# A change to a kernel

A Trainium2 kernel in raw Bass. Each change is traced through the code before it is run; then its result is given, and at the end why.

## The inputs

From the reference program:

~~~python
kernel_name = 'mk_flamingo_gated_d1_seqx_r4_ec1fc5'
~~~

The reference program's inputs, by name, type and shape:

~~~text
x: float32 [32, 256, 256]
ctx_1024: float32 [32, 77, 256]
g_xattn: float32 [1]
g_ffn: float32 [1]
L0_xattn_ln_g: float32 [256]
L0_xattn_ln_b: float32 [256]
L0_xattn_w_in: float32 [1024, 256]
L0_xattn_wp_w1: float32 [128, 256]
L0_xattn_wp_b1: float32 [128]
L0_xattn_wp_ln_g: float32 [128]
L0_xattn_wp_ln_b: float32 [128]
L0_xattn_wp_w2: float32 [3, 128]
L0_xattn_wp_b2: float32 [3]
L0_xattn_w_out: float32 [256, 1024]
L0_xattn_b_out: float32 [256]
L0_ffn_Wq: float32 [256, 256]
L0_ffn_Wk: float32 [256, 256]
L0_ffn_Wv: float32 [256, 256]
L0_ffn_Wo: float32 [256, 256]
L0_ffn_Wff: float32 [256, 256]
~~~

## The kernel

This version passes the check below. Parts that the changes do not touch are left out, as marked.

~~~python
import concourse.bass as bass
from concourse import mybir
from contextlib import ExitStack
F32 = mybir.dt.float32
F16 = mybir.dt.float16
ALU = mybir.AluOpType
ACT = mybir.ActivationFunctionType
AX = mybir.AxisListType
P = 128
NB, NQ, DIM = 32, 256, 256
MK = 77
H, DH = 8, 128
FH, FD = 16, 16
# ... lines 14 to 17 left out
NPAIR = NB // 2
PR = 2 * NQ
PT = PR // P
# ... lines 21 to 29 left out
L2_EPS = 1e-12
# ... lines 31 to 35 left out
HM_TILES = [(0, 1), (2, 3), (4,)]
# ... lines 37 to 43 left out
def build(nc, x, ctx_in, g_x, g_f, ln_g, ln_b, w_in, w_inT, w1T, b1, wln_g, wln_b, w2T, b2, w_outT, b_out,
          wq, wk, wv, wo, woT, wff, out):
# ... lines 46 to 53 left out
    with ExitStack() as keep:
# ... lines 55 to 58 left out
        w = {
            "wT": pair("wT", [P, KT, HD]), "wN": pair("wN", [P, H, DIM]), "woutT": pair("woutT", [P, H, DIM]),
            "wq": pair("wq", [P, KT, DIM]), "wk": pair("wk", [P, KT, DIM]), "wv": pair("wv", [P, KT, DIM]),
# ... lines 62 to 69 left out
        with ExitStack() as first:
            setup_phase(nc, first, w, locals())
        with ExitStack() as second:
            main_phase(nc, second, w, x_rows, out_rows, rk_rows, kr_rows, sq_rows, fixed_rows, parts)
def setup_phase(nc, ctx, w, a):
# ... lines 75 to 80 left out
    def sem(name):
        return ctx.enter_context(nc.semaphore(name))
    full = {
        "wT": sb("s_wT", [P, KT, HD]), "wN": sb("s_wN", [P, H, DIM]), "woutT": sb("s_woutT", [P, H, DIM]),
        "wq": sb("s_wq", [P, KT, DIM]), "wk": sb("s_wk", [P, KT, DIM]), "wv": sb("s_wv", [P, KT, DIM]),
# ... lines 86 to 140 left out
    early, loaded = sem("s_early"), sem("s_loaded")
    x_loaded, c_loaded = [sem("s_xl0"), sem("s_xl1")], sem("s_cl")
    xvar_ready, xr_ready, xnm_ready = sem("s_xvr"), sem("s_xrr"), sem("s_xnr")
    z_ready, grammed, hm_ready = sem("s_zr"), sem("s_grammed"), sem("s_hmr")
    c_var, c_rstd, cnm_ready, cz_ready = sem("s_cvr"), sem("s_crr"), sem("s_cnr"), sem("s_czr")
    ct_turned, ct_full, ct_ready, zc_kept = sem("s_ctt"), sem("s_ctf"), sem("s_ctr"), sem("s_zck")
    f_ready, f_used, ksq_ready, rk_ready = sem("s_fr"), sem("s_fu"), sem("s_ksq"), sem("s_rk")
    kst_ready, kT_ready, kT_stored = sem("s_kstr"), sem("s_kTr"), sem("s_kTs")
    consts, step, turns = sem("s_consts"), sem("s_step"), sem("s_turns")
    pe_step, act_step, pool_step = sem("s_pe"), sem("s_act"), sem("s_pool")
    kr_pe, kr_act, kr_dve, member_ready, fixed_stored, fixed_ready = sem("s_krp"), sem("s_kra"), sem("s_krd"), sem("s_mem"), sem("s_fxs"), sem("s_fx")
    wT_half, wT_split, w_half, wof_half = sem("s_wTh"), sem("s_wTs"), sem("s_wh"), sem("s_wofh")
    LATER = ("wN", "wq", "wk", "wv", "woutT")
# ... lines 154 to 158 left out
    with nc.Block() as block:
        @block.sync
        def _(sp):
            def sp_wait(ready, value):
                sp.wait_ge(ready, value)
                sp.sem_inc(turns, 1)
# ... lines 165 to 173 left out
            def keep_c(i):
                sp_wait(ct_ready, i * CG + CG + START)
                for half in "hl":
                    sp.dma_start(w["zcT"][half][:, :, bass.ds(i * CSTEP, CSTEP)], cT[half][:]).then_inc(zc_kept, 16)
            for waited in (grammed, ct_full, ct_ready, f_used, zc_kept, ct_turned, rk_ready):
                sp.sem_inc(waited, START)
            with nc.allow_non_contiguous_dma(reason="columns of a few values"):
# ... lines 181 to 193 left out
                for name in ("wq", "wk", "wv"):
# ... lines 195 to 202 left out
                load(b2row[:], a["b2"].partition_broadcast(H))
                with sp.Fori(0, NG - 1) as i:
                    sp_wait(cz_ready, i + 1)
                    load_c(i + 1)
                    for half in range(2):
                        sp_wait(z_ready, i * 2 + half + 1)
# ... lines 209 to 224 left out
        def _(pool):
# ... lines 226 to 234 left out
            nc.gpsimd.affine_select(out=w["ident"][:], in_=w["ident"][:], compare_op=ALU.not_equal, fill=1.0,
                                    base=0, pattern=[[-1, P]], channel_multiplier=1).then_inc(consts, 1)
            nc.gpsimd.affine_select(out=offdiag[:], in_=offdiag[:], compare_op=ALU.not_equal, fill=0.0,
                                    base=0, pattern=[[-1, P]], channel_multiplier=1).then_inc(consts, 1)
# ... lines 239 to 244 left out
            for n, (rows, pattern, base, sign) in enumerate((
# ... lines 246 to 248 left out
                nc.gpsimd.affine_select(out=rows, in_=rows, compare_op=ALU.is_ge, fill=0.0, base=base, pattern=pattern,
# ... lines 250 to 261 left out
            def x_part(i, first=False):
                for half in range(2):
                    pool.wait_ge(xvar_ready, i * 2 + half + 1)
                    nc.gpsimd.tensor_tensor(xrs[:, half, :], xvar[:, half, :], mhalf[:, 0:XT], ALU.pow).then_inc(xr_ready, 1)
                    if half == 0 and not first:
# ... lines 267 to 269 left out
            x_part(0, first=True)
# ... lines 271 to 284 left out
        def _(dve):
            done = [0]
            def link(ins):
                done[0] += 1
                ins.then_inc(step, 1)
                dve.wait_ge(step, done[0])
            def tail_link(name, ins):
                link(ins)
                assert done[0] == DVE_TAIL[name]
# ... lines 294 to 322 left out
            def tiles(i, link, following):
# ... lines 324 to 348 left out
                dve.sem_inc(ksq_ready, 1)
                link(0, ratio_num(nc, ft))
                link(0, ratio_den(nc, ft))
                link(0, nc.vector.reciprocal(ft[:, 3, :, :], ft[:, 3, :, :]))
                nc.vector.tensor_tensor(kst[:, bass.ds(i * CG, CG), 1, :], ft[:, 2, :, :], ft[:, 3, :, :],
                                        ALU.mult).then_inc(kst_ready, 1)
            def straight(_, ins):
                link(ins)
# ... lines 357 to 368 left out
            before = done[0]
            with dve.Fori(0, NG - 1) as i:
                count = [0]
                def in_loop(_, ins):
                    count[0] += 1
                    ins.then_inc(step, 1)
                    dve.wait_ge(step, i * STEP_LINKS + before + count[0])
                tiles(i, in_loop, True)
                assert count[0] == STEP_LINKS
            done[0] = before + (NG - 1) * STEP_LINKS
            tiles(NG - 1, straight, False)
            assert done[0] == DVE_LOOPS
# ... lines 381 to 467 left out
            link(nc.vector.reciprocal(lg[:, 4:5], lg[:, 4:5]))
# ... lines 469 to 496 left out
        def _(act):
# ... lines 498 to 560 left out
            for n in range(NG // 2):
                act.wait_ge(pe_step, PE_TAIL[f"turned{n}"])
                steps = slice(2 * n, 2 * n + 2)
                nc.scalar.activation(rows[:, steps, 0:512], f_ps[0:2 * H, steps, :], ACT.Copy).then_inc(kT_ready, 1)
# ... lines 565 to 583 left out
        def _(pe):
# ... lines 585 to 588 left out
            def turn(i, t):
# ... lines 590 to 605 left out
            def tiles(i, following):
                for t in range(CG):
                    if t + 2 < CG:
                        turn(i, t + 2)
                    project(i, t)
                for half in range(2):
                    pe.wait_ge(z_ready, i * 2 + half + 1)
                    for t in range(XT):
                        if following and half == 1 and t == XT // 2:
                            turn(i + 1, 0)
                            turn(i + 1, 1)
# ... lines 617 to 620 left out
            turn(0, 0)
            turn(0, 1)
# ... lines 623 to 625 left out
            passed = [0]
            def reached(name, last):
                passed[0] += 1
                assert passed[0] == PE_TAIL[name]
# ... lines 630 to 747 left out
def products(nc, out, a, at, b, bt, first=True, last=True):
    nc.tensor.matmul(out, a["h"][at], b["h"][bt], start=first, stop=False)
    nc.tensor.matmul(out, a["h"][at], b["l"][bt], start=False, stop=False)
    return nc.tensor.matmul(out, a["l"][at], b["h"][bt], start=False, stop=last)
def moments(nc, link, k0, st, ft, scale=1.0):
# ... lines 753 to 762 left out
    link(k0 + 3, nc.vector.scalar_tensor_tensor(ft[:, 0, :, :], ft[:, 4, :, :], DH / 4.0, ft[:, 2, :, :],
                                                ALU.mult, ALU.add))
def row_moments(nc, link, k0, st, mv, tmp):
    me, qe, mo, qo = (st[:, :, j] for j in (1, 2, 4, 5))
    nc.vector.tensor_tensor(mv[:, :, 0], me, mo, ALU.add)
    nc.vector.tensor_tensor(tmp[:, :, 0], me, mo, ALU.subtract)
    link(k0, nc.vector.tensor_tensor(tmp[:, :, 1], qe, qo, ALU.add))
    nc.vector.tensor_scalar(mv[:, :, 0], mv[:, :, 0], 0.5, None, ALU.mult)
    link(k0 + 1, nc.vector.tensor_tensor(tmp[:, :, 0], tmp[:, :, 0], tmp[:, :, 0], ALU.mult))
    link(k0 + 2, nc.vector.scalar_tensor_tensor(tmp[:, :, 1], tmp[:, :, 0], DIM / 4.0, tmp[:, :, 1], ALU.mult, ALU.add))
def ratio_num(nc, ft):
    return nc.vector.tensor_scalar(ft[:, 2, :, :], ft[:, 1, :, :], 1.0, 2.0, ALU.min, ALU.mult)
def ratio_den(nc, ft):
    return nc.vector.tensor_scalar(ft[:, 3, :, :], ft[:, 1, :, :], 1.0, None, ALU.add)
WORK = 3
GROUPS = 2 * FH // 4
PG = 2
SC = 4
SCORES = 4 * GROUPS
PV_CREDIT, OT_CREDIT = GROUPS, 2
# ... lines 783 to 789 stand in the diff
V4.h G4 M9 V5.h P0 V4.l X7 V5.l G5 G4.h R1 S5 X8 fk0 G4.l M10 M11 P1 fk0.h ldy z G5.h X9 fk1 X10 G5.l S6 fk0.l d0
fk1.h M12 X11 M13 d1 E0 fk1.l X12 L0 R2 S7 X13 d2 d0.o M14 d3 m0.h d1.o m0.l m1.h S8 P2 M15 X14 m1.l X15 d4 d2.o M16
m2.h d3.o d5 m2.l m3.h S9 M17 y0 X16 R3 M18 X17 m3.l X18 d4.o d5.o m4.h M19 S10 m5.h m4.l zT0 X19 P3 m5.l M20 zT0.h
M21 S11 X20 y1 M22 E1 y0.o zT0.f L1 X21 M23 zT0.l X22 R4 zT1 y1.o X23 O0 ln1 zT1.h S12 zT1.f P4 O0. M24 lpow S13 fk2
M25 X24 R5 X25 ln2 P5 fk2.h S14 zT1.l zz0 fk2.l zz1 zz0.h M26 q0 zz1.h zz0.l X26 M27 q1 zz1.l X27 q0.o pk0 E2 M28 M29
X28 S15 pk1 q1.o pk0.h M30 X29 pq0 pk0.l X30 R6 M31 pq1 pk1.h L2 X31 pk1.l P6 pq0.h R7 pq1.h pq0.l P7 pq1.l O1 parts0
# ... lines 796 to 810 stand in the diff
    return group // 4, group % 4 // 2, group % 2
def half(score):
    group, i, e = score // 4, score % 4 // 2, score % 2
    return group, e, 2 * i, 2 * (4 * group + 2 * e + i)
def window(t, h, b2):
    return PAD * (2 * h + b2) + 127 + P * t - MK * h
def tile_heads(t):
    return [h for h in range(H) if MK * h < P * (t + 1) and MK * (h + 1) > P * t]
SQ_LOADS = [sum(len(tile_heads(t)) for t in part) for part in ((0, 1), (2, 3, 4))]
def main_phase(nc, ctx, w, x_rows, out_rows, rk_rows, kr_rows, sq_rows, fixed_rows, parts):
    def sb(name, shape, dt=F32):
        return ctx.enter_context(nc.sbuf_tensor(name, shape, dt))
    def ps(name, shape):
        return ctx.enter_context(nc.psum_tensor(name, shape, F32))
    def sem(name):
        return ctx.enter_context(nc.semaphore(name))
    def pair(name, shape):
        return {half: sb(name + half, shape, F16) for half in "hl"}
    xin, xTf = w["xin"], sb("xTf", [P, PR])
    norm = sb("norm", [P, PT, DIM])
# ... lines 831 to 834 left out
    aux, sqT, wqT = sb("aux", [P, 2, PT, H]), sb("sqT", [H, PR]), pair("wqT", [H, PR])
# ... lines 836 to 843 left out
    x2 = sb("x2", [P, PT, DIM])
    prob, vsp = sb("prob", [P, PG, KT, 4, NQ]), sb("vsp", [P, KT, 2 * VSTEP])
    nm, sums = sb("nm", [P, 2 * SCORES]), sb("sums", [P, 2 * SCORES])
    zb, junk = sb("zb", [P, PT, DIM]), sb("junk", [P, 2, DIM], mybir.dt.bfloat16)
    nrm, nrs, fac = sb("nrm", [P, 2, PT]), sb("nrs", [P, 2, PT]), sb("fac", [P, 5, PT])
    work = [ps(f"work{s}", [P, 512]) for s in range(WORK)]
    sc = [ps(f"score{s}", [P, 512]) for s in range(SC)]
    pvb = ps("attended", [P, 2, NQ])
    filled, drained = [sem(f"filled{s}") for s in range(WORK)], [sem(f"drained{s}") for s in range(WORK)]
    init, rk_in, kr_in, x_ready = sem("init"), sem("rk_in"), sem("kr_in"), w["x_ready"]
    rk_turned, rk_kept, rkc_ready, const_in = sem("rk_turned"), sem("rk_kept"), sem("rkc_ready"), sem("const_in")
    sq_stored, sq_in, wq_in, m_ready = sem("sq_stored"), [sem("sq_first"), sem("sq_rest")], sem("wq_in"), sem("m_ready")
    z_ready = sem("z_ready")
    qsq_ready, rq_ready, wqr_ready, sq_ready = sem("qsq"), sem("rq_ready"), sem("wqr_ready"), sem("sq_ready")
    v2_ready, r2_ready, zz_ready = sem("v2_ready"), sem("r2_ready"), sem("zz_ready")
    hi_ready = [sem("hi_first"), sem("hi_ready")]
    parts_stored, x2_in, y_in = [sem("parts_first"), sem("parts_second")], sem("x2_in"), sem("y_in")
    stack_in = [sem(f"stack{g}") for g in range(4)]
    sc_ready, max_ready, exp_done = sem("sc_ready"), sem("max_ready"), sem("exp_done")
# ... lines 863 to 869 stand in the diff
    def used_by(name, turn):
        k = A_INDEX[name]
        return turn * WORK_USES[k % WORK] + k // WORK
    def uses(name, pair):
        return used_by(name, pair + lead(name))
    def latest(names):
        last = {}
        for name in sorted(names, key=A_INDEX.get):
            last[A_INDEX[name] % WORK] = name
        return last.items()
    def wait_filled(eng, pair, *names):
        for s, name in latest(names):
            eng.wait_ge(filled[s], uses(name, pair) + 1)
    def wait_drained(eng, pair, *names):
        for s, name in latest(names):
            eng.wait_ge(drained[s], uses(name, pair) + 1)
    def wait_free(eng, name, pair):
        eng.wait_ge(drained[A_INDEX[name] % WORK], uses(name, pair))
    def fill(ins, name):
        ins.then_inc(filled[A_INDEX[name] % WORK], 1)
    def drain(ins, name):
        ins.then_inc(drained[A_INDEX[name] % WORK], 1)
    def key_cols(half, lo_h, hi_h):
        return fvp[half][:, 0:2 * H * PAD].rearrange("p (n c) -> p n c", c=PAD)[:, 2 * lo_h:2 * hi_h, 127:PAD]
    def emptied(e, half):
        kind, c = e[:-1], int(e[-1])
        if kind == "m":
            b2, tiles = c // 3, HM_TILES[c % 3]
            r, n = HM_ROWS[tiles[0]], len(tiles)
            return (mT[half][0:r, b2, tiles[0]:tiles[-1] + 1, :],
                    md[0:r, c % 2, 0:n * 2 * P].rearrange("p (t n) -> p t n", n=2 * P), MS)
        bk = bank(e)
        if kind == "fk":
            lo_h, hi_h = HEAD_PARTS[c]
            return (key_cols(half, lo_h, hi_h),
                    bk[:, 0:(hi_h - lo_h) * PM].rearrange("p (n m) -> p n m", m=MK), FV / WS)
        if kind == "G":
            lo_h, hi_h = HEAD_PARTS[c % 3]
            return (G[half][:, c // 3, :].rearrange("p (b n) -> p b n", b=2)[:, :, lo_h * MK:hi_h * MK],
                    bk[:, 0:(hi_h - lo_h) * PM].rearrange("p (b n) -> p b n", b=2), 1.0 / WS)
        if kind == "zz":
            return zzT[half][:, c, :], bk[:, :], 1.0
        return qk[kind[1]][half][:, c, :], bk[:, :], (1.0 / 16 if kind == "pq" else 1.0) / WS
    def value_tiles(e, half):
        b2, c = int(e[-1]) // 3, int(e[-1]) % 3
# ... lines 915 to 945 stand in the diff
            for waited in (*stack_in, ob_ready, vs_ready, stored):
                sp.sem_inc(waited, START)
            sp.sem_inc(sc_ready, SC_CREDIT)
            sp.sem_inc(exp_done, EXP_CREDIT)
            sp.sem_inc(pv_done, PV_CREDIT)
            sp.sem_inc(ot_done, OT_CREDIT)
            def sp_wait(ready, value):
                sp.wait_ge(ready, value)
                sp.sem_inc(turns, 1)
            def sp_wait_drained(pair, *names):
                for s, name in latest(names):
                    sp_wait(drained[s], uses(name, pair) + 1)
            def sp_wait_filled(pair, *names):
                for s, name in latest(names):
                    sp_wait(filled[s], uses(name, pair) + 1)
            def a_part(step, a):
                if step == "ldx":
                    if isinstance(a, int) and a == 0:
                        return
                    sp_wait(z_ready, a)
                    sp.dma_start(xin[:], x_rows[bass.ds(a * PR, PR), :].rearrange("(t p) d -> p t d", p=P)).then_inc(x_ready, 16)
                elif step == "ldy":
                    sp_wait(zz_ready, a)
                    sp_wait(x2_in, a * 16)
                    sp.dma_start(x2S[:], x_rows[bass.ds(a * PR, PR), :].rearrange("(t p) d -> p t d", p=P)).then_inc(y_in, 16)
                elif step == "aux":
                    sp_wait_drained(a, "a0")
                    for landed, loads in zip(sq_in, SQ_LOADS):
                        sp_wait(landed, a * loads * 16)
                    sp.dma_start(sq_rows, sqT[:]).then_inc(sq_stored, 16)
                elif step == "wq":
                    sp_wait_drained(a, "a1")
                    sp_wait_filled(a - 1, "y1")
# ... lines 979 to 981 left out
                elif step == "sqe":
                    sp_wait(sq_stored, a * 16 + 16)
                    sp_wait_drained(a - 1, "d5")
                    for t in range(HT):
                        for h in tile_heads(t):
                            lo, hi = max(MK * h, P * t) - P * t, min(MK * (h + 1) - P * t, HM_ROWS[t])
                            sp.dma_start(sqE[lo:hi, t, :], sq_rows[h, :].partition_broadcast(hi - lo)).then_inc(sq_in[t > 1], 16)
                elif step == "ldr":
                    sp_wait_filled(a - 1, "y1")
                    for n, half in enumerate("hl"):
                        sp.dma_start(Vp[half][KR_ROW:KR_ROW + H, :, HT - 1, :],
                                     kr_rows[n, bass.ds(2 * a, 2)].rearrange("b h o -> h b o")).then_inc(kr_in, 16)
                elif step in ("parts0", "parts1"):
                    c = int(step[-1])
                    sp_wait_drained(a, f"pq{c}", f"pk{c}")
                    for g in (c, 2 + c):
                        sp_wait(stack_in[g], a * 32 + START)
                    for n, x in enumerate("qk"):
                        for m, half in enumerate("hl"):
                            for copy in ((m, 2 + m), (2 * m, 2 * m + 1))[n]:
                                sp.dma_start(parts[n, 4 * c:4 * c + 4, :, copy].rearrange("q e d n -> (q e) d n"),
                                             qk[x][half][:, c, :]).then_inc(parts_stored[c], 16)
                elif step[:-1] == "back":
                    g = int(step[-1])
                    b2, t = g // 2, g % 2
                    cols = slice(b2 * NQ, (b2 + 1) * NQ)
                    if b2 == 0:
                        sp_wait(parts_stored[t], a * 128 + 128)
                    sp_wait(sc_ready, a * SCORES - (3 - g) * SCORES // 4 + SC_CREDIT)
                    for n, stack in enumerate((qstack, kstack)):
                        sp.dma_start(stack[:, 4 * t:4 * t + 4, cols],
                                     parts[n, 4 * t:4 * t + 4].rearrange("q e c d n -> (e c d) q n")[:, :, cols]).then_inc(stack_in[g], 16)
                elif step == "res":
                    sp_wait_drained(a, "y1")
                    sp_wait(ob_ready, a + START)
                    sp.dma_start(x2[:], x2S[:]).then_inc(x2_in, 16)
            def b_part(step, b):
                if step == "out":
                    sp_wait(ob_ready, b + 1 + START)
                    sp.dma_start(out_rows[bass.ds(b * PR, PR), :].rearrange("(t p) d -> p t d", p=P),
                                 zb[:]).then_inc(stored, 16)
            sp.dma_start(md[:, 0, 0:P], rk_rows[:, 0:(HT - 1) * P].rearrange("b (t p) -> t b p", p=P)).then_inc(rk_in, 16)
            sp.dma_start(md[0:NB, 1, 0:KR_ROW], rk_rows[:, (HT - 1) * P:HM]).then_inc(rk_in, 16)
            sp.wait_ge(w["kr_stored"], 64)
            for n, half in enumerate("hl"):
                for b2 in range(2):
                    sp.dma_start(Vp[half][ONE_ROW:ONE_ROW + 1, b2, HT - 1, :], fixed_rows[0, n:n + 1]).then_inc(const_in, 16)
                    sp.dma_start(mT[half][ONE_ROW:ONE_ROW + 1, b2, HT - 1, :], fixed_rows[1, n:n + 1]).then_inc(const_in, 16)
            run(sp, a_part, b_part)
            sp.wait_ge(stored, 16 * NPAIR + START)
        @block.tensor
        def _(pe):
            ident = w["ident"]
            def a_part(e, a):
                if e not in A_INDEX:
# ... lines 1037 to 1040 left out
                if kind in ("zT", "zz"):
                    pe.wait_ge(z_ready if kind == "zT" else zz_ready, a + 1)
# ... lines 1043 to 1065 left out
                elif kind == "V":
                    b2, tiles = c // 3, HM_TILES[c % 3]
                    if c == 0:
                        wait_drained(pe, a, "fk2")
                        if isinstance(a, int) and a == 0:
                            pe.wait_ge(init, 2)
                    for n, t in enumerate(tiles):
                        heads = tile_heads(t)
                        for h in heads:
                            last = products(nc, bk[:, n * DIM:(n + 1) * DIM],
                                            fvp, (ALL, slice(window(t, h, b2), window(t, h, b2) + P)),
                                            w["woutT"], (ALL, h), h == heads[0], h == heads[-1])
                elif kind == "d":
                    b2, tiles = c // 3, HM_TILES[c % 3]
                    if c == 0:
                        wait_drained(pe, a, "G5")
                    for n, t in enumerate(tiles):
                        r = HM_ROWS[t]
                        for k in range(KT):
                            last = products(nc, bk[0:r, n * 2 * P:(n + 1) * 2 * P],
                                            G, (ALL, k, slice(b2 * HM + t * P, b2 * HM + t * P + r)),
                                            xT, (ALL, k, slice(b2 * NQ, (b2 + 1) * NQ)), k == 0, k == KT - 1)
                elif kind == "a":
                    pe.wait_ge((sq_ready, wqr_ready)[c], a + 1)
                    for t in range(PT):
                        last = nc.tensor.transpose(bk[0:H, t * P:(t + 1) * P], aux[:, c, t, :], ident[:])
                elif kind == "y":
                    wait_drained(pe, a, f"V{3 * c + 2}")
                    pe.wait_ge(m_ready, a * 6 + 3 * c + 3)
                    if c == 0:
                        pe.wait_ge(kr_in, a * 32 + 32)
                        pe.wait_ge(wq_in, a * 32 + 32)
                        pe.wait_ge(const_in, 128)
                    for r in range(2):
                        for t in range(HT):
                            last = products(nc, bk[:, r * DIM:(r + 1) * DIM],
# ... lines 1102 to 1114 stand in the diff
                            last = products(nc, bk[:, r * DIM:(r + 1) * DIM],
                                            zzT, (ALL, k, slice((2 * c + r) * P, (2 * c + r + 1) * P)),
                                            w["wv"], (ALL, k), k == 0, k == KT - 1)
                fill(last, e)
                if e == "fk2" and isinstance(a, int) and a == 0:
                    pe.wait_ge(rk_in, 32)
                    nc.tensor.transpose(pvb[:, 0, 0:P], md[:, 0, 0:P], ident[:])
                    nc.tensor.transpose(pvb[0:KR_ROW, 0, P:P + NB], md[0:NB, 1, 0:KR_ROW], ident[0:NB, 0:NB]).then_inc(rk_turned, 1)
            def b_part(step, b):
                if step == "out":
                    return
                kind, n = step[0], int(step[1:].rstrip("."))
                if step.endswith("."):
                    return
                if kind == "S":
                    (b2, t, k), i = unit(n // 2), n % 2
                    if n % 4 == 0:
                        pe.wait_ge(stack_in[n // 4], b * 32 + 32 + START)
                    pe.wait_ge(exp_done, b * 2 * SCORES + 2 * last_use(2 * n + 1, SC, SCORES) + 2 + EXP_CREDIT)
                    for jj in range(2):
                        j = 4 * t + 2 * i + jj
                        for e in range(2):
                            rows = slice(64 * e, 64 * e + 64)
                            last = nc.tensor.matmul(sc[2 * i + e][:, jj * NQ:(jj + 1) * NQ],
                                                    kstack[rows, j, b2 * NQ + k * P:b2 * NQ + (k + 1) * P],
                                                    qstack[rows, j, b2 * NQ:(b2 + 1) * NQ], start=True, stop=True)
                    last.then_inc(sc_ready, 2)
                elif kind == "P":
                    b2, t, k = unit(n)
                    pe.wait_ge(vs_ready, b * GROUPS + n + 1 + START)
                    if n % 2 == 0:
                        pe.wait_ge(ot_done, b * 4 + n // 2 + OT_CREDIT)
                    for e in range(2):
                        for j in range(4):
                            last = nc.tensor.matmul(pvb[32 * j:32 * j + 32, t, :],
                                                    vsp[:, k, (4 * e + j) * 2 * FD:(4 * e + j + 1) * 2 * FD],
                                                    prob[:, n % PG, e, j, :], start=(e == 0 and k == 0),
                                                    stop=(e == 1 and k == KT - 1))
                    last.then_inc(pv_done, 1)
                elif kind == "O":
                    wait_free(pe, step, b)
                    pe.wait_ge(ot_done, b * 4 + 2 * (n // 2) + 2 + OT_CREDIT)
                    for k in range(2):
# ... lines 1158 to 1168 stand in the diff
            def a_part(e, a):
                e, _, part = e.partition(".")
                if e[:-1] == "zT" and part in ("h", "f"):
                    c, bk = int(e[-1]), bank(e)
                    if part == "h":
                        wait_filled(act, a, e)
                    else:
                        act.wait_ge(xT_ready, a * KT + c)
                    ins = nc.scalar.activation(xT["h"][:, c, :] if part == "h" else xTf[:], bk[:, :], ACT.Identity,
                                               scale=w["gcol"][:, c:c + 1], bias=w["bcol"][:, c:c + 1])
                    if part == "f":
                        drain(ins, e)
                elif e[0] == "V" and part == "h":
                    wait_filled(act, a, e)
                    act.wait_ge(rkc_ready, a + 1)
                    for dst, src, scale, _ in value_tiles(e, "h"):
                        last = nc.scalar.activation(dst, src, ACT.Copy, scale=scale)
                    last.then_inc(hi_ready[lead(e)], 1)
                elif e == "a0" and part == "v":
# ... lines 1188 to 1190 left out
                elif e == "a1" and part == "h":
                    wait_filled(act, a, e)
                    act.wait_ge(wq_in, a * 32)
                    nc.scalar.activation(wqT["h"][:], bank(e)[0:H, :], ACT.Copy, scale=MS).then_inc(hi_ready[lead(e)], 1)
                elif part == "h":
# ... lines 1196 to 1200 left out
                    if e[:-1] in ("pq", "pk"):
                        act.wait_ge(parts_stored[int(e[-1])], a * 128)
                    dst, src, scale = emptied(e, "h")
                    nc.scalar.activation(dst, src, ACT.Copy, scale=scale).then_inc(hi_ready[lead(e)], 1)
                    if e == "fk2" and isinstance(a, int) and a == 0:
# ... lines 1206 to 1210 left out
                elif e[:-1] == "pv" and part == "v":
                    c = int(e[-1])
                    wait_filled(act, a, e)
                    act.wait_ge(vs_ready, a * GROUPS + START)
                    drain(nc.scalar.activation(v[:, 2 * c:2 * c + 2, :], bank(e)[:, :].rearrange("p (t o) -> p t o", o=DIM),
                                               ACT.Copy, scale=VS / WS), e)
            def b_part(step, b):
# ... lines 1218 to 1220 left out
                if kind == "X":
                    g, e, j, u = half(n)
                    act.wait_ge(max_ready, b * SCORES + n + 1)
                    if n % 4 == 0:
                        act.wait_ge(pv_done, b * GROUPS + last_use(g, PG, GROUPS) + 1 + PV_CREDIT)
# ... lines 1226 to 1229 left out
                elif kind == "E":
                    act.wait_ge(pv_done, b * GROUPS + 2 * n + 2 + PV_CREDIT)
# ... lines 1232 to 1234 left out
                elif kind == "O" and step.endswith("."):
# ... lines 1236 to 1245 left out
                elif step == "F3":
                    act.wait_ge(fac_ready, b + 1)
                    for t in range(PT):
                        last = nc.scalar.activation(zb[:, t, :], zb[:, t, :], ACT.Gelu, scale=fac[:, 4, t:t + 1])
# ... lines 1250 to 1252 left out
        def _(pool):
# ... lines 1254 to 1258 left out
            def a_part(e, a):
                if e == "rk":
                    pool.wait_ge(rk_kept, 2)
                    wait_drained(pool, a - 1, "V5")
                    nc.gpsimd.tensor_copy(rkc[:, 0:HT - 1, :], rk_all[:, 0:HT - 1, bass.ds(2 * a, 2)])
                    nc.gpsimd.tensor_copy(rkc[0:KR_ROW, HT - 1, :], rk_all[0:KR_ROW, HT - 1, bass.ds(2 * a, 2)]).then_inc(rkc_ready, 1)
                elif e == "qpow":
# ... lines 1266 to 1268 left out
                elif e == "lpow":
                    pool.wait_ge(v2_ready, a + 1)
                    nc.gpsimd.tensor_tensor(l2r[:], l2v[:], w["mhalf"][:, 0:PT], ALU.pow).then_inc(r2_ready, 1)
            def b_part(step, b):
                if step == "F1":
                    wait_drained(pool, b, f"O{PT - 1}")
                    nc.gpsimd.tensor_tensor(nrs[:].rearrange("p j t -> p (j t)"), nrm[:].rearrange("p j t -> p (j t)"),
                                            w["phalf"][:, 0:2 * PT], ALU.pow).then_inc(nrm_ready, 1)
            run(pool, a_part, b_part)
        @block.vector
        def _(dve):
            def a_part(e, a):
                def link(k, ins):
                    ins.then_inc(a_step, 1)
                    dve.wait_ge(a_step, a * A_STEPS + k)
                full, e = e, e.split(".")[0]
                kind, c = e[:-1], e[-1]
                part = full[len(e) + 1:]
                if (e in A_INDEX or kind == "m") and part in ("", "h", "f"):
                    return
                if e == "z":
                    dve.wait_ge(x_ready, a * 16 + 16)
                    nc.vector.tensor_copy(st4[:], w["stats"][:, bass.ds(a * PT, PT), :]).then_inc(st_ready, 1)
                    dve.wait_ge(st_ready, a + 1)
                    if not (isinstance(a, int) and a < 2):
                        wait_filled(dve, a - 2, "zz1")
                    for t in range(PT):
                        last = nc.vector.tensor_scalar(norm[:, t, :], xin[:, t, :], st4[:, t, 0:1], st4[:, t, 1:2],
# ... lines 1297 to 1314 stand in the diff
                    if kind == "m":
                        ins.then_inc(m_ready, 1)
                    else:
                        drain(ins, e)
                elif kind == "zT" and part == "l":
                    wait_drained(dve, a, e)
                    nc.vector.tensor_tensor(xT["l"][:, int(c), :], xTf[:], xT["h"][:, int(c), :],
                                            ALU.subtract).then_inc(xT_ready, 1)
                elif kind == "q":
                    t, half = int(c) // 2, int(c) % 2
                    wait_filled(dve, a, e)
                    for h in range(4):
                        last = nc.vector.bn_stats(qst[:, t, 4 * half + h, :], bank(e)[:, h * DH:(h + 1) * DH])
                    drain(last, e)
                elif e == "qs1":
                    wait_drained(dve, a, f"q{2 * PT - 1}")
                    wait_filled(dve, a - 1, "a1")
                    moments(nc, link, 1, qst[:], qft, WS)
                    dve.sem_inc(qsq_ready, 1)
                    ratio_num(nc, qft)
                    link(5, ratio_den(nc, qft))
                    link(6, nc.vector.reciprocal(qft[:, 3, :, :], qft[:, 3, :, :]))
                    link(7, nc.vector.tensor_tensor(qft[:, 2, :, :], qft[:, 2, :, :], qft[:, 3, :, :], ALU.mult))
                    nc.vector.tensor_tensor(aux[:, 1, :, :], qft[:, 2, :, :], bc(w["wwv"][:].unsqueeze(1), [P, PT, H]),
                                            ALU.mult).then_inc(wqr_ready, 1)
                elif e == "qs2":
                    dve.wait_ge(rq_ready, a + 1)
                    wait_filled(dve, a - 1, "a0")
                    nc.vector.tensor_tensor(aux[:, 0, :, :], rq[:], bc(w["cvec"][:].unsqueeze(1), [P, PT, H]),
                                            ALU.mult).then_inc(sq_ready, 1)
                elif kind == "d":
                    c = int(c)
                    b2, tiles = c // 3, HM_TILES[c % 3]
# ... lines 1348 to 1355 left out
                    drain(nc.vector.tensor_tensor(
                        md[0:r, c % 2, 0:n * 2 * P].rearrange("p (t n) -> p t n", n=2 * P),
                        bank(e)[0:r, 0:n * 2 * P].rearrange("p (t n) -> p t n", n=2 * P),
                        sqE[0:r, tiles[0]:tiles[-1] + 1, b2 * NQ:(b2 + 1) * NQ], ALU.mult), e)
# ... lines 1360 to 1367 left out
                elif e == "ln1":
                    wait_drained(dve, a, "y1")
# ... lines 1370 to 1374 left out
                elif e == "ln2":
                    dve.wait_ge(r2_ready, a + 1)
                    if not (isinstance(a, int) and a == NPAIR - 1):
                        wait_filled(dve, a + 1, "zT1")
# ... lines 1379 to 1382 left out
            def b_part(step, b):
# ... lines 1384 to 1386 left out
                def link(k, ins):
                    ins.then_inc(b_step, 1)
                    dve.wait_ge(b_step, b * B_STEPS + k)
# ... lines 1390 to 1393 left out
                elif kind == "M":
                    dve.wait_ge(sc_ready, b * SCORES + n // 2 * 2 + 2 + SC_CREDIT)
                    u = half(n)[3]
                    nc.vector.tensor_reduce(nm[:, u:u + 2], sc[n % SC][:, :].rearrange("p (u q) -> p u q", q=NQ),
                                            AX.X, ALU.max, negate=True).then_inc(max_ready, 1)
                elif kind == "R":
                    b2, t, k = unit(n)
                    units = slice(8 * n, 8 * n + 8)
                    if n == 0 and isinstance(b, int) and b == 0:
                        dve.wait_ge(init, 3)
                    dve.wait_ge(exp_done, b * 2 * SCORES + 8 * n + 8 + EXP_CREDIT)
                    link(n + 1, nc.vector.reciprocal(sums[:, units], sums[:, units]))
                    if n == 0:
                        wait_drained(dve, b, "pv1")
                    dve.wait_ge(pv_done, b * GROUPS + n - 1 + PV_CREDIT)
                    src = v[:, 2 * b2 + k, t * P:(t + 1) * P].rearrange("p (j e d) -> p e j d", e=2, d=FD)
                    dst = vsp[:, k, :].rearrange("p (e x) -> p e x", x=VSTEP)[:, :, 0:4 * 2 * FD]
                    nc.vector.tensor_tensor(dst.rearrange("p e (j y) -> p e j y", y=2 * FD)[:, :, :, 0:FD], src,
                                            bc(sums[:, units].rearrange("p (e j) -> p e j", j=4).unsqueeze(3), [P, 2, 4, FD]),
# ... lines 1413 to 1424 stand in the diff
                    dve.wait_ge(x2_in, b * 16 + 16)
                    nc.vector.scalar_tensor_tensor(zb[:].rearrange("p t o -> p (t o)"), zb[:].rearrange("p t o -> p (t o)"),
                                                   w["tg"][:, 1:2], x2[:].rearrange("p t o -> p (t o)"),
                                                   ALU.mult, ALU.add).then_inc(ob_ready, 1)
            run(dve, a_part, b_part)
def kernel(**inputs):
    import numpy as np
    import concourse.bacc as bacc
    from concourse.bass_utils import run_bass_kernel_spmd
    def turned(name):
        return np.ascontiguousarray(np.asarray(inputs[name]).T)
    def given(name):
        return np.ascontiguousarray(np.asarray(inputs[name]))
    nc = bacc.Bacc("TRN2", target_bir_lowering=False, num_devices=1)
    arrays = {
        "x": given("x"), "ctx_in": given("ctx_1024"), "g_x": given("g_xattn"), "g_f": given("g_ffn"),
        "ln_g": given("L0_xattn_ln_g"), "ln_b": given("L0_xattn_ln_b"),
        "w_in": given("L0_xattn_w_in"), "w_inT": turned("L0_xattn_w_in"),
        "w1T": turned("L0_xattn_wp_w1"), "b1": given("L0_xattn_wp_b1"),
        "wln_g": given("L0_xattn_wp_ln_g"), "wln_b": given("L0_xattn_wp_ln_b"),
        "w2T": turned("L0_xattn_wp_w2"), "b2": given("L0_xattn_wp_b2"),
        "w_outT": turned("L0_xattn_w_out"), "b_out": given("L0_xattn_b_out"),
        "wq": given("L0_ffn_Wq"), "wk": given("L0_ffn_Wk"), "wv": given("L0_ffn_Wv"),
# ... lines 1448 to 1455 left out
~~~

## The check

Each version is built for the chip and then run in the instruction-level simulator with its race detector on. The run must end, and the outputs must be finite and agree with the reference within bounds. A version can fail by a data race, a semaphore race, a deadlock, NaN or inf, wrong values, a read of memory that it has not written, or a refusal by the build. The simulator fills memory that was never written with NaN and refuses most reads of bytes that still belong to an earlier tile. The race detector takes semaphore waits and drains, with what follows from them, as order. Queue order serves between TensorE's matmuls and transposes, except in the row-tile case below; on another engine it does not order a compute instruction's write after an earlier compute instruction's read, whatever the distance. It also counts as data races, when nothing orders them, two engines on one PSUM bank and 32-partition quadrant, reads included; two matmuls from different row tiles of one tiling mode into one bank and quadrant; and two Pool instructions in which different Q7 cores both read or both write the same 16 partitions, the cores being counted from each operand's start partition. A wait on an engine's compute instruction covers its earlier compute instructions. Most reads of SBUF or PSUM bytes last written under another tensor's name are refused, padding included.

## Change 1, to the kernel above

~~~diff
--- before.py
+++ after.py
@@ -783,7 +783,7 @@
 EXP_CREDIT = 2 * SCORES
 VSTEP = 4 * 2 * FD + FD
 SC_CREDIT = SCORES
-A_STEPS, B_STEPS = 11, GROUPS + 5
+A_STEPS, B_STEPS, F_STEPS = 11, GROUPS, 5
 ORDER = """
 rk V0 qs1 V1 V0.h V0.l S0 qpow V1.h G0 M0 G1 G0.h V1.l S1 X0 M1 G2 G1.h G0.l X1 G1.l a1 M2 G2.h S2 a1.h V2 G2.l X2
 a1.l G3 qs2 V2.h wq M3 a0 G3.h V2.l a0.v M4 V3 X3 aux M5 ldx G3.l X4 ldr R0 S3 V4 V3.h M6 X5 M7 V3.l sqe X6 S4 V5 M8
@@ -796,15 +796,45 @@
 parts1 E3 L3 O2 O1. O3 O2. q2 O3. back0 back1 q3 F1 q2.o pv0 q3.o F2 q4 pv0.v q5 q4.o F3 q6 q5.o q7 q6.o back2 back3
 pv1 q7.o F4 pv1.v out res
 """.split()
+HEAD = """
+fk0 +rk ldx +ldr fk1 +ldy fk0.h fk0.l fk1.h fk1.l z fk2 fk2.h zT0 +ldx fk2.l zT1 zT0.h zT0.f zT1.h zT0.l zT1.f zT1.l
+q0 q1 q0.o q2 q1.o q3 q2.o q4 q3.o q5 q4.o +z q6 q5.o q7 q6.o q7.o +G0 +V0 +qs1 +V1 +V0.h +qpow +V0.l +V1.h +G1 +G0.h
++V1.l +G1.h +G0.l +G2 +G1.l +a1 +G2.h +G2.l +a1.h +G3 +a1.l +G3.h +qs2 +a0 +G3.l +V2 +a0.v +V2.h +aux +V2.l +V3 +V4
++V3.h +sqe +V3.l +V5 +V4.h +G4 +V5.h +V4.l +G4.h +V5.l +G5 +G4.l +fk0 +G5.h +G5.l +fk1 +wq +fk0.h +fk0.l +d0 +fk1.h
++fk1.l +d1 +d0.o +d2 +d1.o +d3 +m0.h +m1.h +m0.l +m1.l +d4 +d2.o +d3.o +m2.h +d5 +m2.l +m3.h +y0 +d4.o +m3.l +m4.h
++d5.o +m4.l +m5.h +m5.l +y1 +y0.o +zT0 +y1.o +zT0.h +fk2 +ln1 +zT1 +fk2.h +zT1.h +zT0.f +lpow +zT0.l +ln2 +zT1.f
++fk2.l +zz0 +zT1.l +zz1 +zz0.h +q0 +zz1.h +zz0.l +zz1.l +q1 +q0.o +pk0 +q1.o +pk1 +pk0.h +pk0.l +pq0 +pk1.h +pk1.l
++pq1 +pq0.h +pq0.l +q2 +pq1.h +parts0 +q3 +q2.o +pq1.l +q4 +q3.o +pv0 +res +q4.o +parts1 +q5 +pv0.v +q6 +q5.o +q7
++q6.o +back0 +pv1 +q7.o +pv1.v +back1 +back2 +back3
+""".split()
+TAIL = """
+rk G0 S0 G0.h qs1 V0 V1 V0.h M0 qpow G0.l V0.l V1.h a1 S1 X0 G1 V1.l M1 G1.h G2 a1.h G1.l G2.h X1 V2 G2.l a1.l G3 V2.h
+S2 qs2 V2.l G3.h a0 M2 V3 a0.v M3 X2 aux G3.l ldy M4 X3 V4 wq M5 X4 R0 S3 X5 M6 sqe V3.h S4 M7 P0 V4.h V3.l X6 V4.l G4
+X7 M8 G5 V5 M9 G4.h S5 R1 G5.h V5.h G4.l P1 X8 G5.l ldr V5.l d0 X9 M10 M11 X10 S6 d1 M12 X11 M13 X12 S7 R2 d2 M14 X13
+d0.o E0 S8 d1.o m0.h d3 L0 m1.h m0.l X14 M15 P2 m1.l X15 d4 d2.o d3.o m2.h m2.l m3.h d5 M16 S9 M17 X16 y0 M18 X17 M19
+R3 X18 m3.l X19 d4.o d5.o P3 m4.h y0.o m5.h m4.l S10 E1 S11 m5.l R4 y1 L1 M20 M21 X20 M22 X21 M23 X22 O0 y1.o ln1 P4
+O0. S12 X23 M24 lpow S13 M25 X24 ln2 X25 M26 zz0 zz1 R5 zz0.h S14 M27 zz1.h P5 zz0.l X26 zz1.l X27 M28 pk0 M29 X28 R6
+S15 E2 pk1 pk0.h M30 X29 M31 pq0 pk0.l X30 L2 X31 P6 pk1.h R7 pq1 pq0.h pk1.l pq0.l P7 pq1.h parts0 pq1.l O1 E3 L3 O2
+O1. O3 O2. O3. pv0 F1 back2 pv1 pv0.v back0 F2 parts1 pv1.v F3 +S0 +S1 +M0 +M1 +M2 +X0 F4 back1 +X1 +M3 res +X2 +S2
+back3 +M4 +X3 out +M5 +X4 +S3 +R0 +M6 +X5 +M7 +X6 +S4 +P0 +M8 +X7 +M9 +X8 +S5 +R1 +M10 +P1 +X9 +M11 +X10 +S6 +M12 +E0
++X11 +M13 +L0 +X12 +S7 +M14 +X13 +R2 +X14 +M15 +S8 +P2 +M16 +X15 +M17 +X16 +S9 +R3 +M18 +P3 +X17 +M19 +X18 +S10 +M20
++E1 +X19 +M21 +X20 +S11 +R4 +L1 +X21 +M22 +M23 +X22 +S12 +P4 +M24 +X23 +M25 +X24 +S13 +M26 +X25 +R5 +X26 +M27 +S14 +P5
++M28 +X27 +M29 +X28 +S15 +O0 +M30 +X29 +R6 +X30 +O1 +M31 +E2 +X31 +L2 +P6 +O0. +R7 +P7 +O1. +E3 +L3 +O2 +O3 +O2. +O3.
++F1 +F2 +F3 +F4 +out
+""".split()
 CHUNKS = [s for s in ORDER if any(t.startswith(s + ".") for t in ORDER)]
 A_INDEX = {name: k for k, name in enumerate(CHUNKS)}
-FIRST_PROJECTION = min(("pq0", "pk0", "pv0"), key=A_INDEX.get)
 WORK_USES = [len(range(s, len(CHUNKS), WORK)) for s in range(WORK)]
 def lead(step):
     if step[0] in "SMXRPELOF" or step == "out":
         return 2
     return 0 if step.split(".")[0].rstrip("0123456789") in ("z", "zT", "fk", "q", "ldx") else 1
-HALVES = [[s[:-2] for s in ORDER if s.endswith(".h") and s[:2] != "zT" and lead(s) == n] for n in range(2)]
+def plain(token):
+    return token.lstrip("+")
+def halves(order, n):
+    return [s[:-2] for s in map(plain, order) if s.endswith(".h") and s[:2] != "zT" and lead(s) == n]
+def first_projection(order):
+    return next(s for s in map(plain, order) if s in ("pq0", "pk0", "pv0"))
 def last_use(n, slots, count):
     return n - slots if n >= slots else max(m for m in range(count) if m % slots == n % slots) - count
 def unit(group):
@@ -863,7 +893,7 @@
     vs_ready, pv_done, ot_done = sem("vs_ready"), sem("pv_done"), sem("ot_done")
     nrm_ready, fac_ready = sem("nrm_ready"), sem("fac_ready")
     gelu_ready, ob_ready, stored = sem("gelu_ready"), sem("ob_ready"), sem("stored")
-    a_step, b_step, turns = sem("a_step"), sem("b_step"), sem("turns")
+    a_step, b_step, f_step, turns = sem("a_step"), sem("b_step"), sem("f_step"), sem("turns")
     xT_ready, ot_half, st_ready = sem("xT_ready"), sem("ot_half"), sem("st_ready")
     def bank(name):
         return work[A_INDEX[name] % WORK]
@@ -915,31 +945,36 @@
         for n, t in enumerate(HM_TILES[c]):
             r = HM_ROWS[t]
             yield Vp[half][0:r, b2, t, :], bank(e)[0:r, n * DIM:(n + 1) * DIM], rkc[0:r, t, b2:b2 + 1], Vp["h"][0:r, b2, t, :]
+    running = {"order": ORDER}
     def run(eng, a_part, b_part, passed=None):
         def part_of(s, pair):
             (b_part if lead(s) == 2 else a_part)(s, pair)
-        def short_turn(t):
-            left_out = [[] for _ in range(WORK)]
-            def pass_slot(slot):
-                if passed and left_out[slot]:
-                    passed(left_out[slot], t)
-                    left_out[slot] = []
-            for s in ORDER:
-                if 0 <= t - lead(s) < NPAIR:
-                    if s in A_INDEX:
-                        pass_slot(A_INDEX[s] % WORK)
-                    part_of(s, t - lead(s))
-                elif s in A_INDEX:
-                    left_out[A_INDEX[s] % WORK].append(s)
+        def short_turns(first, order):
+            running["order"] = order
+            waiting = [[(first + n, s) for n in range(2) for s in CHUNKS[slot::WORK]] for slot in range(WORK)]
+            def pass_over(slot, upto=None):
+                left_out = []
+                while waiting[slot] and waiting[slot][0] != upto:
+                    t, s = waiting[slot].pop(0)
+                    assert not 0 <= t - lead(s) < NPAIR
+                    left_out.append((t, s))
+                if passed and left_out:
+                    passed(left_out)
+            for token in order:
+                s, t = plain(token), first + (token[0] == "+")
+                if s in A_INDEX:
+                    slot = A_INDEX[s] % WORK
+                    pass_over(slot, (t, s))
+                    waiting[slot].pop(0)
+                part_of(s, t - lead(s))
             for slot in range(WORK):
-                pass_slot(slot)
-        short_turn(0)
-        short_turn(1)
+                pass_over(slot)
+        short_turns(0, HEAD)
+        running["order"] = ORDER
         with eng.Fori(0, NPAIR - 2) as i:
             for s in ORDER:
                 part_of(s, i + 2 - lead(s))
-        short_turn(NPAIR)
-        short_turn(NPAIR + 1)
+        short_turns(NPAIR, TAIL)
     with nc.Block() as block:
         @block.sync
         def _(sp):
@@ -1102,13 +1137,13 @@
                                             mT, (slice(0, Y_ROWS[t]), c, t, slice(r * P, (r + 1) * P)),
                                             Vp, (slice(0, Y_ROWS[t]), c, t), t == 0, t == HT - 1)
                 elif kind in ("pq", "pk"):
-                    if e == FIRST_PROJECTION:
+                    if e == first_projection(running["order"]):
                         wait_drained(pe, a, "zz1")
                     for k in range(KT):
                         last = products(nc, bk[:, :], w["w" + kind[1]], (ALL, k, slice(c * P, (c + 1) * P)), zzT, (ALL, k),
                                         k == 0, k == KT - 1)
                 elif kind == "pv":
-                    if e == FIRST_PROJECTION:
+                    if e == first_projection(running["order"]):
                         wait_drained(pe, a, "zz1")
                     for r in range(2):
                         for k in range(KT):
@@ -1158,11 +1193,12 @@
                         last = products(nc, bank(step)[:, :], oT, (ALL, k, slice(n * P, (n + 1) * P)), w["wof"], (ALL, k),
                                         k == 0, k == 1)
                     fill(last, step)
-            def passed(steps, turn):
-                slot = A_INDEX[steps[0]] % WORK
-                pe.wait_ge(drained[slot], used_by(steps[0], turn))
-                pe.sem_inc(filled[slot], len(steps))
-                pe.sem_inc(drained[slot], len(steps))
+            def passed(left_out):
+                turn, step = left_out[0]
+                slot = A_INDEX[step] % WORK
+                pe.wait_ge(drained[slot], used_by(step, turn))
+                pe.sem_inc(filled[slot], len(left_out))
+                pe.sem_inc(drained[slot], len(left_out))
             run(pe, a_part, b_part, passed)
         @block.scalar
         def _(act):
@@ -1297,18 +1333,18 @@
                                                        ALU.subtract, ALU.mult)
                     last.then_inc(z_ready, 1)
                 elif kind == "V" and part == "l":
-                    done = HALVES[lead(e)]
+                    done = halves(running["order"], lead(e))
                     dve.wait_ge(hi_ready[lead(e)], a * len(done) + done.index(e) + 1)
                     for dst, src, scale, hi in value_tiles(e, "l"):
                         last = nc.vector.scalar_tensor_tensor(dst, src, scale, hi, ALU.mult, ALU.subtract)
                     drain(last, e)
                 elif e == "a1" and part == "l":
-                    done = HALVES[lead(e)]
+                    done = halves(running["order"], lead(e))
                     dve.wait_ge(hi_ready[lead(e)], a * len(done) + done.index(e) + 1)
                     drain(nc.vector.scalar_tensor_tensor(wqT["l"][:], bank(e)[0:H, :], MS, wqT["h"][:],
                                                          ALU.mult, ALU.subtract), e)
                 elif part == "l" and kind != "zT":
-                    done = HALVES[lead(e)]
+                    done = halves(running["order"], lead(e))
                     dve.wait_ge(hi_ready[lead(e)], a * len(done) + done.index(e) + 1)
                     dst, src, scale = emptied(e, "l")
                     ins = nc.vector.scalar_tensor_tensor(dst, src, scale, emptied(e, "h")[0], ALU.mult, ALU.subtract)
@@ -1413,12 +1449,14 @@
                                             ALU.mult).then_inc(vs_ready, 1)
                 elif step == "F2":
                     dve.wait_ge(nrm_ready, b + 1)
-                    base = GROUPS
-                    link(base + 1, nc.vector.tensor_scalar(fac[:, 0, :], nrs[:, 0, :], L2_EPS, None, ALU.max))
-                    link(base + 2, nc.vector.reciprocal(fac[:, 1, :], fac[:, 0, :]))
-                    link(base + 3, nc.vector.tensor_tensor(fac[:, 2, :], nrs[:, 1, :], fac[:, 1, :], ALU.mult))
-                    link(base + 4, nc.vector.tensor_scalar(fac[:, 2, :], fac[:, 2, :], L2_EPS, None, ALU.max))
-                    link(base + 5, nc.vector.reciprocal(fac[:, 3, :], fac[:, 2, :]))
+                    def fac_link(k, ins):
+                        ins.then_inc(f_step, 1)
+                        dve.wait_ge(f_step, b * F_STEPS + k)
+                    fac_link(1, nc.vector.tensor_scalar(fac[:, 0, :], nrs[:, 0, :], L2_EPS, None, ALU.max))
+                    fac_link(2, nc.vector.reciprocal(fac[:, 1, :], fac[:, 0, :]))
+                    fac_link(3, nc.vector.tensor_tensor(fac[:, 2, :], nrs[:, 1, :], fac[:, 1, :], ALU.mult))
+                    fac_link(4, nc.vector.tensor_scalar(fac[:, 2, :], fac[:, 2, :], L2_EPS, None, ALU.max))
+                    fac_link(5, nc.vector.reciprocal(fac[:, 3, :], fac[:, 2, :]))
                     nc.vector.tensor_tensor(fac[:, 4, :], fac[:, 1, :], fac[:, 3, :], ALU.mult).then_inc(fac_ready, 1)
                 elif step == "F4":
                     dve.wait_ge(gelu_ready, b + 1)
~~~

### Trace

1. Hunks in order.
 - Constants: `A_STEPS, B_STEPS, F_STEPS = 11, GROUPS, 5`, so the five F2 links leave `b_step`.
 - New token lists `HEAD` (turns 0 and 1, "+" marking turn 1) and `TAIL` (turns 16 and 17). `FIRST_PROJECTION` and `HALVES` become the functions `first_projection(order)` and `halves(order, n)`.
 - A new semaphore `f_step`.
 - `run`: two `short_turn` calls per end become one `short_turns` call; `running["order"]` names the list in force. Touched: the `filled` and `drained` counts of the three work banks.
 - PE: the `zz1` wait is chosen per order; `passed` takes (turn, step) pairs.
 - DVE: the three `.l` branches count `hi_ready` through `halves(running["order"], lead(e))`.
 - F2: `fac_link` counts on `f_step`.

2. Chunk indices. From `ORDER`, `CHUNKS` is V0 V1 G0 G1 G2 a1 V2 G3 a0 V3 V4 V5 G4 G5 fk0 fk1 d0 to d5 y0 zT0 y1 zT1 O0 fk2 zz0 zz1 q0 q1 pk0 pk1 pq0 pq1 O1 O2 O3 q2 q3 pv0 q4 q5 q6 q7 pv1, which is 47 names. Slots modulo 3:
 - slot 0: V0 G1 V2 V3 G4 fk1 d2 d5 y1 fk2 q0 pk1 O1 q2 q4 q7
 - slot 1: V1 G2 G3 V4 G5 d0 d3 y0 zT1 zz0 q1 pq0 O2 q3 q5 pv1
 - slot 2: G0 a1 a0 V5 fk0 d1 d4 zT0 O0 zz1 pk0 pq1 O3 pv0 q6

3. Does `HEAD` keep each slot's order, so that `assert not 0 <= t - lead(s) < NPAIR` holds? In turn 0 only lead 0 is live: slot 0 has fk1 fk2 q0 q2 q4 q7, slot 1 has zT1 q1 q3 q5, slot 2 has fk0 zT0 q6, and `HEAD` gives those sequences. In turn 1, slot 0 reads V0 G1 V2 V3 G4 fk1 d2 d5 y1 fk2 q0 pk1 q2 q4 q7. Slot 1 reads V1 G2 G3 V4 G5 d0 d3 y0 zT1 zz0 q1 pq0 q3 q5 pv1. Slot 2 reads G0 a1 a0 V5 fk0 d1 d4 zT0 zz1 pk0 pq1 pv0 q6. All match, and the passed-over names have lead 2, pair -1. The assert does not fire here.

4. The same for `TAIL`. Turn 16: slot 0 V0 G1 V2 V3 G4 d2 d5 y1 pk1 O1; slot 1 V1 G2 G3 V4 G5 d0 d3 y0 zz0 pq0 O2 pv1; slot 2 G0 a1 a0 V5 d1 d4 O0 zz1 pk0 pq1 O3 pv0. Turn 17 has O1, O2 and O0, O3. In order, so the builder accepts it on this point.

5. Do the early waits in `HEAD` get their counts? SP's `+ldr` does `sp_wait_filled(a - 1, "y1")` with a = 0: `used_by("y1", 0)` is 0 + 24 // 3 = 8, so the wait is for 9 on slot 0. PE reaches 9 on passing over d2, d5, y1 before `fk2`: V0 G1 V2 V3 G4 (5), fk1 (6), then three more. PE's `fk2` needs nothing from SP beyond `rk_in`, whose DMAs precede `run`. That wait is met by `pe.sem_inc(filled[slot], len(left_out))`.

6. `+z` with a = 1 rewrites `norm` without the a - 2 wait. Can PE still be transposing pair 0 out of it? DVE has already taken `q0.o`, whose `wait_filled(dve, a, e)` follows PE's zT matmuls, and a wait on an engine's compute instruction covers its earlier compute instructions. Ordered.

7. F2 on `f_step`: five increments per pair, waits `b * F_STEPS + k`; pair 0 waits for 1 to 5, pair 7 for 36 to 40, pair 15 for 76 to 80. `b_step` keeps the R links `n + 1` for n = 0 to 7, eight per pair, which is `GROUPS` = 2·16 // 4 = 8. The counts agree even when TAIL moves F2 of pair 14 relative to later R steps.

8. `halves`. The old list came from `ORDER`, where each `.h` occurs once: for lead 0 it was fk0, fk1, fk2, length 3. The new one is `[s[:-2] for s in map(plain, order) if s.endswith(".h") and s[:2] != "zT" and lead(s) == n]`. Is a name that stands twice in `HEAD` counted twice? `HEAD` has `fk0.h`, `fk1.h`, `fk2.h` and also `+fk0.h`, `+fk1.h`, `+fk2.h`. `plain` strips the sign, nothing removes duplicates, and `lead("fk0.h")` is 0. So `halves(HEAD, 0)` is [fk0, fk1, fk2, fk0, fk1, fk2], length 6.

9. The wait that uses it is `dve.wait_ge(hi_ready[lead(e)], a * len(done) + done.index(e) + 1)`.
 - Turn 0, a = 0: fk0.l waits for 1, fk1.l for 2, fk2.l for 3. ACT's `.then_inc(hi_ready[lead(e)], 1)` supplies 1, 2, 3.
 - Turn 1, a = 1: `+fk0.l` waits for 1·6 + 0 + 1 = 7. ACT's `+fk0.h` brings the count to 4 only.

 Inside `short_turns(0, HEAD)` the order in force is `HEAD`; `running["order"] = ORDER` is set only after it. In the loop, a = 2 gives 2·3 + 0 + 1 = 7, which is right, so just turn 1 of `HEAD` is off.

10. Can ACT run ahead and supply 7? ACT adds 5 with `+fk1.h`, whose slot 0 predecessor G4 was drained before. The sixth needs PE's `+fk2`. PE issues `+fk0` in slot 2; the next chunk of that slot is `+d1`, and the bank is handed back only when DVE's `+fk0.l` does `drain(ins, e)`. PE's free wait for d1 is in lines left out, but there is also a printed block: `+y0` waits `m_ready` for pair 0, which DVE raises in m0.l to m2.l, all after `+fk0.l` in `HEAD`. PE issues `+fk2` after `+y0`. So the count stays at 5 at most, and the seventh increment belongs to pair 2 in the loop, later still. DVE waits for PE and ACT, and they wait for DVE.

11. Lead 1 in `HEAD`: each name occurs once and a = 0, so the indices follow ACT's order. In `TAIL`, a = 15 with each name once, and the product agrees with the 15 earlier pairs. Only lead 0 is broken.

12. Weighing. The miscount at `+fk0.l` holds on every schedule: DVE asks for 7 where at most 5 can come before it moves. The printed lines before that point showed no race or illegal operand; a race somewhere in the reordered head remains possible but is not shown. The forecast is a hang of DVE, PE and ACT in the second turn of the head.

Verdict before the run: it deadlocks (chance of passing: 3 in 100).

### Result

The version deadlocked.

~~~text
DeadlockException: Deadlock detected!
simulate(): machine quiescent with 43 timeline(s) still parked — deadlock:
  core 0 I-1879: parked on SemWait { wait: SyncWait { sync_type: semaphore, id: 149, ant_name: Some("drained2"), wait_mode: sem_ge_imm, wait_value: Some(26), wait_reg: None }, receive_overhead_ns: 0 }
  core 0 I-2587: parked on SemWait { wait: SyncWait { sync_type: semaphore, id: 149, ant_name: Some("drained2"), wait_mode: sem_ge_imm, wait_value: Some(20), wait_reg: None }, receive_overhead_ns: 29 }
~~~

## Trying a fix

Step 8 found it. The message's `drained2` wait for 20 is the free wait for `+d1` (15 + 5), which needs `+fk0.l`; 26 is `parts0` awaiting `pk0` (15 + 10 + 1). A repair must count each name once. Besides, `TAIL` puts `back2` before `back0`, skipping the `parts_stored` wait.

~~~diff
--- before.py
+++ after.py
@@ -833,5 +833,5 @@
     return token.lstrip("+")
 def halves(order, n):
-    return [s[:-2] for s in map(plain, order) if s.endswith(".h") and s[:2] != "zT" and lead(s) == n]
+    return list(dict.fromkeys(s[:-2] for s in map(plain, order) if s.endswith(".h") and s[:2] != "zT" and lead(s) == n))
 def first_projection(order):
     return next(s for s in map(plain, order) if s in ("pq0", "pk0", "pv0"))
@@ -1041,6 +1041,5 @@
                     b2, t = g // 2, g % 2
                     cols = slice(b2 * NQ, (b2 + 1) * NQ)
-                    if b2 == 0:
-                        sp_wait(parts_stored[t], a * 128 + 128)
+                    sp_wait(parts_stored[t], a * 128 + 128)
                     sp_wait(sc_ready, a * SCORES - (3 - g) * SCORES // 4 + SC_CREDIT)
                     for n, stack in enumerate((qstack, kstack)):
~~~

`halves(HEAD, 0)` becomes fk0, fk1, fk2, so `+fk0.l` waits for 4, which ACT's `+fk0.h` supplies; lead 1 is unchanged. The unconditional `parts_stored` wait orders `back2` after the stores of `parts0`, which come earlier in every list, so it cannot block forever. It adds two `turns` increments per pair, which no printed wait counts. The remaining risk is a race in the reordered head or tail that rests on left-out lines. Chance of passing: 80 in 100.

The patched version passed the check.

The run confirms that the two hunks together suffice; the patched version was not run on a chip. Reading 20 as the free wait for `+d1` guesses at left-out lines. The first hunk cures the hang. The second was not run alone: it orders `back2`, adds nothing for `back3`, since `back1` has waited already, and keeps `TAIL` as it stands. By the printed lines, swapping `back2` and `back0` there would order the read too, but that was not run.

## Why change 1 failed

The rule is in `a * len(done) + done.index(e) + 1`: `done` must list each name of one pair once. The old `HALVES` came from `ORDER`, where each occurs once; `HEAD` holds two turns.

The code shows a second fault, which the failing run did not reach. A DMA that reads what earlier DMAs wrote needs their completion counts, as the Trainium skill's page "DMA: Bandwidth & Descriptors" states. `back2` reads `parts` with `b2` equal to 1, so `if b2 == 0:` gives it no wait. In `ORDER` and `HEAD`, `back0` comes first and its wait protects it; `TAIL` turns the two round.

A chip would likely hang on the first fault as well: the skill's page "Debugging Trainium Hangs" lists unsatisfiable semaphore waits as a cause.

The trace in hindsight. The forecast was right, and by the real cause. Steps 8 and 9 decided it, and both hold on a recount, as do the 47 chunks of step 2 and the limit of 5 increments in step 10.

Step 10 left PE's free wait for `d1` to left-out lines and used the printed `m_ready` wait of `+y0` as well. The message's 20 on `drained2` equals the count after which `d1` may take the bank, so it likely settles that doubt. Step 12 left open a race in the reordered head. The patched version's pass shows none there; the unordered read lay in `TAIL`, whose tokens step 4 checked for slot order only, and the patch had closed it before any run reached it. Step 7 has its counts right but is wrong that `TAIL` moves F2 of pair 14 relative to later R steps: as in `ORDER`, F2 stands there after `R7` of its own pair and before `R0` of the next.

To carry over. When a step list that covered one turn is replaced by one that unrolls two, check every count derived from it: a `len` or `index` multiplied by the pair number must still see each name of one pair once. When steps change places, check also which of them carried a wait for the others.
